# Per-batch LoRA conditioning and routed LoRA FFN folded to rank 16, run over batch pairs with hand-placed semaphores on five engines

A Trainium2 kernel in raw Bass, reviewed for correctness before it was run.

## The reference

~~~python
import numpy as np
import jax
import jax.numpy as jnp
def _softmax(x, axis=-1):
    return jax.nn.softmax(x, axis=axis)
def _gelu(x):
    return jax.nn.gelu(x, approximate=True)
def _silu(x):
    return jax.nn.silu(x)
def _sigmoid(x):
    return jax.nn.sigmoid(x)
def _layernorm(x, axis=-1, eps=1e-05):
    m = jnp.mean(x, axis=axis, keepdims=True)
    v = jnp.var(x, axis=axis, keepdims=True)
    return (x - m) / jnp.sqrt(v + eps)
def _scatter_add(tgt, idx, src, axis=0):
    return tgt.at[idx].add(src)
def _segment_sum(src, seg, n):
    return jax.ops.segment_sum(src, seg, n)
kernel_name = 'mk_adaln_ffn_d1_seqx_r2_6c5863'
def setup_inputs(seed: int=0):
    np.random.seed(seed)
    _w = jnp.asarray
    def _rec_inputs():
        import jax
        import jax.numpy as jnp
        _rk = jax.random.key(seed)
        x = -0.000125 + 0.9999 * jax.random.normal(jax.random.fold_in(_rk, 1), (8, 512, 2048), jnp.float32)
        _lenS = 512 - jax.random.randint(jax.random.fold_in(_rk, 7), (8,), 0, max(1, 512 // 4) + 1, jnp.int32)
        _lenS2 = 512 - jax.random.randint(jax.random.fold_in(_rk, 8), (8,), 0, max(1, 512 // 4) + 1, jnp.int32)
        itok_B_3_7 = jax.random.randint(jax.random.fold_in(_rk, 11), (8,), 3, 8, jnp.int32)
        return (x, itok_B_3_7)
    x, itok_B_3_7 = _rec_inputs()
    def _L0_cond_setup():
        import jax, jax.numpy as jnp
        import numpy as np
        RANK = 16
        ALPHA = 16.0
        SCALING = ALPHA / RANK
        N_ADAPTERS = 8
        IN_F = 2048
        OUT_F = 2048
        BATCH = 4
        SEQ = 1024
        key = jax.random.key(seed)
        kx, ka, kb, ki = jax.random.split(key, 4)
        x = jax.random.normal(kx, (BATCH, SEQ, IN_F), dtype=jnp.float32)
        A = jax.random.normal(ka, (N_ADAPTERS, OUT_F, RANK), dtype=jnp.float32) * 0.02
        B = jax.random.normal(kb, (N_ADAPTERS, RANK, IN_F), dtype=jnp.float32) * 0.02
        adapter_ids = jax.random.randint(ki, (BATCH,), 0, N_ADAPTERS, dtype=jnp.int32)
        return {'x': x, 'A': A, 'B': B, 'adapter_ids': adapter_ids}
    _L0_cond_all = _L0_cond_setup()
    _L0_cond_in = {k: v for k, v in _L0_cond_all.items() if k in ('A', 'B')}
    del _L0_cond_all
    def _L0_ffn_setup():
        import jax, jax.numpy as jnp
        import numpy as np
        import math
        B, S, IN, OUT = (4, 1024, 2048, 2048)
        E, R, K = (8, 64, 128)
        SCALE = 64.0 / 64.0
        MULTIPLIER = 1.0
        key = jax.random.key(seed)
        ks = jax.random.split(key, 6)
        return {'x': jax.random.normal(ks[0], (B, S, IN), jnp.float32), 'W_org': jax.random.normal(ks[1], (OUT, IN), jnp.float32) * 0.02, 'lora_down': jax.random.normal(ks[2], (E, IN, R), jnp.float32) * 0.02, 'lora_up': jax.random.normal(ks[3], (E, R, OUT), jnp.float32) * 0.02, 'lora_keys': jax.random.normal(ks[4], (E, K), jnp.float32), 'Wq': jax.random.normal(ks[5], (K, IN), jnp.float32) * 0.02}
    _L0_ffn_all = _L0_ffn_setup()
    _L0_ffn_in = {k: v for k, v in _L0_ffn_all.items() if k in ('W_org', 'lora_down', 'lora_up', 'lora_keys', 'Wq')}
    del _L0_ffn_all
    return {'x': x, 'itok_B_3_7': itok_B_3_7, 'L0_cond_A': _L0_cond_in['A'], 'L0_cond_B': _L0_cond_in['B'], 'L0_ffn_W_org': _L0_ffn_in['W_org'], 'L0_ffn_lora_down': _L0_ffn_in['lora_down'], 'L0_ffn_lora_up': _L0_ffn_in['lora_up'], 'L0_ffn_lora_keys': _L0_ffn_in['lora_keys'], 'L0_ffn_Wq': _L0_ffn_in['Wq']}
def reference(x, itok_B_3_7, L0_cond_A, L0_cond_B, L0_ffn_W_org, L0_ffn_lora_down, L0_ffn_lora_up, L0_ffn_lora_keys, L0_ffn_Wq):
    import jax
    import jax.numpy as jnp
    def _L0_cond_ref(x, A, B, adapter_ids):
        import jax, jax.numpy as jnp
        import numpy as np
        RANK = 16
        ALPHA = 16.0
        SCALING = ALPHA / RANK
        N_ADAPTERS = 8
        IN_F = 2048
        OUT_F = 2048
        BATCH = 4
        SEQ = 1024
        B_sel = B[adapter_ids]
        A_sel = A[adapter_ids]
        Bx = jnp.einsum('bni,bri->bnr', x, B_sel)
        out = jnp.einsum('bnr,bor->bno', Bx, A_sel)
        return out * SCALING
    def _L0_ffn_ref(x, W_org, lora_down, lora_up, lora_keys, Wq):
        import jax, jax.numpy as jnp
        import numpy as np
        import math
        B, S, IN, OUT = (4, 1024, 2048, 2048)
        E, R, K = (8, 64, 128)
        SCALE = 64.0 / 64.0
        MULTIPLIER = 1.0
        base = jnp.einsum('bsi,oi->bso', x, W_org)
        q = jnp.einsum('bi,ki->bk', x.mean(axis=1), Wq)
        scores = jnp.einsum('bk,ek->be', q, lora_keys) / math.sqrt(K)
        coeffs = jax.nn.softmax(scores, axis=-1)
        h = jnp.einsum('bsi,eir->bser', x, lora_down)
        delta = jnp.einsum('be,bser,ero->bso', coeffs, h, lora_up)
        return base + delta * (SCALE * MULTIPLIER)
    x = x + _L0_ffn_ref(_L0_cond_ref(x, L0_cond_A, L0_cond_B, itok_B_3_7), L0_ffn_W_org, L0_ffn_lora_down, L0_ffn_lora_up, L0_ffn_lora_keys, L0_ffn_Wq)
    return x
_drawn_inputs = setup_inputs
def setup_inputs(seed=0):
    import zlib
    import numpy as np
    out = dict(_drawn_inputs(seed))
    spreads = {}
    factors = {'L0_ffn_lora_down': 8.0, 'L0_ffn_lora_up': 8.0, 'L0_ffn_lora_keys': 8.0, 'L0_ffn_Wq': 8.0}
    for name, (base, spread) in spreads.items():
        noise = np.random.default_rng([zlib.crc32(name.encode()), seed]).standard_normal(out[name].shape)
        drawn = base * np.exp(spread * noise) if base else spread * noise
        out[name] = jnp.asarray(drawn.astype(out[name].dtype))
    for name, factor in factors.items():
        out[name] = (out[name] * factor).astype(out[name].dtype)
    return out
~~~

## The kernel

A first version; none has passed the check yet.

The kernel folds each batch's adapter matrix into `W_org`, `lora_down` and `Wq`, so the layer becomes a rank-16 product per batch. The pooled rank-16 activation gives the softmax coefficients, which weight the folded LoRA path and add it to the folded base weight. Both rank-16 factors are split into three bf16 parts, and eight of the nine part products are packed into one K=128 bf16 matmul per output chunk. Batch pairs alternate between two halves of `xs`, so loads, the next pair's projection and stores overlap the current pair's updates.

~~~python
import concourse.bass as bass
from concourse import mybir
from contextlib import ExitStack
F32 = mybir.dt.float32
BF16 = mybir.dt.bfloat16
ALU = mybir.AluOpType
ACT = mybir.ActivationFunctionType
AX = mybir.AxisListType
P = 128
PRODUCTS = ((0, 0), (0, 1), (1, 0), (0, 2), (2, 0), (1, 1), (1, 2), (2, 1))
def lora_ffn(nc, x, ids, a_tab, b_tab, w_cat, up, keys_t, ident, sel_x, sel_m, y):
    NB, _, _, S = x.shape
    C = x.shape[2]
    R = a_tab.shape[3]
    O = up.shape[2]
    ER = w_cat.shape[2] - O - P
    KE = ER // P
    E = keys_t.shape[1]
    K = keys_t.shape[0]
    NA = a_tab.shape[0]
    PAIRS = NB // 2
    OJ = O // S
    CW = w_cat.shape[2]
    WCH = 2
    WP = C // WCH
    WRING = 3
    XP = 4
    XC = C // XP
    LAST = PAIRS - 1
    SCORE_SCALE = 1.0 / (S * float(K) ** 0.5)
    NPROD = len(PRODUCTS)
    assert NPROD * R == P and 2 * R * OJ == P and E // 2 == KE
    ctx = ExitStack()
    with ctx:
        def sb(name, shape, dt):
            return ctx.enter_context(nc.sbuf_tensor(name, shape, dt))
        def pb(name, shape, dt=F32):
            return ctx.enter_context(nc.psum_tensor(name, shape, dt))
        def sem(name):
            return ctx.enter_context(nc.semaphore(name))
        xs = sb("xs", [P, 4 * C * S], F32)
        xv = xs[:, :].rearrange("p (s c t) -> p s c t", s=4, c=C)
        up_sb = sb("up_sb", [P, KE, O], F32)
        pw = sb("pw", [P, PAIRS, S], F32)
        gt = sb("gt", [P, KE, NB * R], F32)
        b_all = sb("b_all", [P, NB, C * R], F32)
        b_cur = [sb(f"b_cur{i}", [P, C * R], F32) for i in range(2)]
        scratch = sb("scratch", [P, C * P], F32)
        a_ord = scratch[:, :].rearrange("p (c m) -> p c m", c=C)
        m_slots = [scratch[:, i * C * P // 2:(i + 1) * C * P // 2].bitcast(BF16) for i in range(2)]
        x_part = [[sb(f"x_part{i}_{k}", [R, S], BF16) for k in range(3)] for i in range(2)]
        x_rest = sb("x_rest", [R, S], F32)
        x_slots = [sb(f"x_slots{i}", [P, S], BF16) for i in range(2)]
        m_rest = sb("m_rest", [P, S], F32)
        m_part = [sb(f"m_part{k}", [P, S], BF16) for k in range(3)]
        g_scaled = sb("g_scaled", [P, KE, 2, R], F32)
        selx_sb = sb("selx_sb", [R, 3, P], BF16)
        selm_sb = sb("selm_sb", [P, 3, 2, P], BF16)
        ident_sb = m_part[0][:, :].bitcast(F32)[:, 0:P]
        wat_sb = m_part[1][:, :].bitcast(F32)[:, 0:NB * R]
        keys_sb = sb("keys_sb", [P, E], F32)
        ka = sb("ka", [R, NB, E], F32)
        ones = sb("ones", [R, P], F32)
        x_sum = [sb(f"x_sum{i}", [R, 1], F32) for i in range(2)]
        sum_wide = [sb(f"sum_wide{i}", [R, P], F32) for i in range(2)]
        smax = sb("smax", [P, 2], F32)
        sdif = sb("sdif", [P, 2, E], F32)
        sexp = sb("sexp", [P, 2, E], F32)
        ssum = sb("ssum", [P, 2], F32)
        srec = sb("srec", [P, 2], F32)
        coef = sdif
        a_raw = xs[:, C * S:C * S + NB * C * R].rearrange("p (b c r) -> p b c r", b=NB, c=C)
        w_ring = xs[:, 2 * C * S:2 * C * S + WRING * WCH * CW].rearrange(
            "p (n c m) -> p n c m", n=WRING, c=WCH)
        bx_ps = [pb(f"bx_ps{i}", [P, S]) for i in range(2)]
        m_ps = pb("m_ps", [P, S])
        sel_ps = [pb(f"sel_ps{i}", [P, S]) for i in range(2)]
        y_ps = [pb(f"y_ps{i}", [P, S]) for i in range(3)]
        NY = len(y_ps)
        p_ps = [y_ps[0], y_ps[1], y_ps[2], sel_ps[0]]
        g_ps, wat_ps = sel_ps[1], m_ps
        const_in = sem("const_in")
        a_in = sem("a_in")
        b_in = sem("b_in")
        up_in = sem("up_in")
        w_in = [sem(f"w_in{i}") for i in range(WRING)]
        x_in = [[sem(f"x_in{i}_{k}") for k in range(XP)] for i in range(2)]
        stored = [[sem(f"stored{i}_{k}") for k in range(XP)] for i in range(2)]
        ones_set = sem("ones_set")
        a_ordered = sem("a_ordered")
        w_used = sem("w_used")
        g_copied = sem("g_copied")
        wat_copied = sem("wat_copied")
        pw_act = sem("pw_act")
        pw_dve = sem("pw_dve")
        gt_mm = sem("gt_mm")
        ka_mm = sem("ka_mm")
        gt_copied = sem("gt_copied")
        ka_copied = sem("ka_copied")
        b_ready = [sem(f"b_ready{i}") for i in range(2)]
        bx_done = [sem(f"bx_done{i}") for i in range(2)]
        x1_done = [sem(f"x1_done{i}") for i in range(2)]
        wide_done = [sem(f"wide_done{i}") for i in range(2)]
        xr_done = [sem(f"xr_done{i}") for i in range(2)]
        x2_done = [sem(f"x2_done{i}") for i in range(2)]
        x3_done = [sem(f"x3_done{i}") for i in range(2)]
        xsel_mm = [sem(f"xsel_mm{i}") for i in range(2)]
        x_slots_done = [sem(f"x_slots_done{i}") for i in range(2)]
        scores_mm = sem("scores_mm")
        max_done = sem("max_done")
        dif_done = sem("dif_done")
        exp_done = sem("exp_done")
        sum_done = sem("sum_done")
        rec_done = sem("rec_done")
        coef_done = sem("coef_done")
        g_scaled_done = sem("g_scaled_done")
        delta_mm = sem("delta_mm")
        mf_done = sem("mf_done")
        m1_done = sem("m1_done")
        mr_done = sem("mr_done")
        m2_done = sem("m2_done")
        m3_done = sem("m3_done")
        msel_mm = sem("msel_mm")
        m_slots_done = sem("m_slots_done")
        y_mm = sem("y_mm")
        y_added = sem("y_added")
        block = ctx.enter_context(nc.Block())
        def slot_of(pair, i):
            return (pair % 2) * 2 + i
        def chunks(pair, i, c, n=1):
            return xs[:, bass.ds((slot_of(pair, i) * C + c) * S, n * S)]
        @block.sync
        def _(sp):
            def load_x(pair, i):
                for k in range(XP):
                    sp.dma_start(chunks(pair, i, k * XC, XC),
                                 x_rows(x, pair, i, k)).then_inc(x_in[i][k], 16)
            def x_rows(t, pair, i, k):
                return t[bass.ds(pair * 2 + i, 1), :, k * XC:(k + 1) * XC, :].rearrange(
                    "b p c t -> (b p) (c t)")
            adapter = [sp.value_load(ids[0:1, b:b + 1], min_val=0, max_val=NA - 1) for b in range(NB)]
            for b in range(NB):
                sp.dma_start(a_raw[:, b, :, :].rearrange("p c r -> p (c r)"),
                             a_tab[bass.ds(adapter[b], 1), :, :, :].rearrange("a p c r -> (a p) (c r)")
                             ).then_inc(a_in, 16)
            def load_w(n):
                sp.dma_start(w_ring[:, n % WRING, :, :].rearrange("p c m -> p (c m)"),
                             w_cat[:, n * WCH:(n + 1) * WCH, :].rearrange("p c m -> p (c m)")
                             ).then_inc(w_in[n % WRING], 16)
            load_w(0)
            for dst, src in ((ident_sb, ident), (keys_sb[:, :], keys_t),
                             (selx_sb[:, :, :], sel_x), (selm_sb[:, :, :, :], sel_m)):
                sp.dma_start(dst, src).then_inc(const_in, 16)
            for b in range(NB):
                sp.dma_start(b_all[:, b, :],
                             b_tab[bass.ds(adapter[b], 1), :, :, :].rearrange("a p c r -> (a p) (c r)")
                             ).then_inc(b_in, 16)
            for n in range(1, WP):
                if n >= WRING:
                    sp.wait_ge(w_used, n - WRING + 1)
                load_w(n)
            load_x(0, 0)
            sp.wait_ge(a_ordered, NB)
            load_x(0, 1)
            sp.dma_start(up_sb[:, :, :], up).then_inc(up_in, 16)
            sp.wait_ge(w_used, WP)
            for i in range(2):
                for k in range(XP):
                    sp.wait_ge(x_in[i][k], 16)
                load_x(1, i)
            def store(pair, i, k):
                sp.wait_ge(y_added, pair * (2 * C) + (i * C + (k + 1) * XC))
                sp.dma_start(x_rows(y, pair, i, k), chunks(pair, i, k * XC, XC)).then_inc(stored[i][k], 16)
            def reload(pair, i, k):
                sp.wait_ge(stored[i][k], pair * 16 + 16)
                sp.wait_ge(x_in[i][k], pair * 16 + 32)
                sp.dma_start(chunks(pair, i, k * XC, XC),
                             x_rows(x, pair + 2, i, k)).then_inc(x_in[i][k], 16)
            for g in range(PAIRS):
                for k in range(XP):
                    store(g, 0, k)
                for k in range(XP):
                    store(g, 1, k)
                    if g < PAIRS - 2:
                        reload(g, 0, k)
                if g < PAIRS - 2:
                    for k in range(XP):
                        reload(g, 1, k)
            for i in range(2):
                for k in range(XP):
                    sp.wait_ge(stored[i][k], 16 * PAIRS)
        @block.tensor
        def _(pe):
            pe.wait_ge(a_ordered, NB)
            for n in range(WP):
                pe.wait_ge(w_in[n % WRING], 16 * (n // WRING + 1))
                for cc in range(WCH):
                    c = n * WCH + cc
                    w = w_ring[:, n % WRING, cc, :]
                    on = dict(start=(c == 0), stop=(c == C - 1))
                    for j in range(OJ):
                        nc.tensor.matmul(p_ps[j][:, :], a_ord[:, c, :], w[:, j * S:(j + 1) * S], **on)
                    nc.tensor.matmul(g_ps[:, :], a_ord[:, c, :], w[:, O:O + ER], **on)
                    last = nc.tensor.matmul(wat_ps[:, 0:NB * R], w[:, O + ER:CW], a_ord[:, c, :], **on)
                last.then_inc(w_used, 1)
            def bx(pair, i, first, end):
                if first == 0:
                    pe.wait_ge(b_ready[i], pair + 1)
                for c in range(first, end):
                    if c % XC == 0:
                        pe.wait_ge(x_in[i][c // XC], pair * 16 + 16)
                    mm = nc.tensor.matmul(bx_ps[i][0:R, :], b_cur[i][:, c * R:(c + 1) * R],
                                          chunks(pair, i, c), start=(c == 0), stop=(c == C - 1))
                if end == C:
                    mm.then_inc(bx_done[i], 1)
            bx(0, 0, 0, C)
            pe.wait_ge(const_in, 16 * 4)
            pe.wait_ge(g_copied, 1)
            for k in range(KE):
                mm = nc.tensor.transpose(g_ps[:, k * P:(k + 1) * P], m_rest[:, k * P:(k + 1) * P],
                                         ident_sb)
            mm.then_inc(gt_mm, 1)
            pe.wait_ge(wat_copied, 1)
            for b in range(NB):
                mm = nc.tensor.matmul(wat_ps[0:R, b * E:(b + 1) * E], wat_sb[:, b * R:(b + 1) * R],
                                      keys_sb[:, :], start=True, stop=True)
            mm.then_inc(ka_mm, 1)
            bx(0, 1, 0, C)
            pe.wait_ge(pw_act, 2 * PAIRS)
            pe.wait_ge(pw_dve, 2 * PAIRS)
            pe.wait_ge(gt_copied, 1)
            pe.wait_ge(ka_copied, 1)
            pe.wait_ge(up_in, 16)
            def select_x(pair, i):
                pe.wait_ge(x3_done[i], pair + 1)
                for k in range(3):
                    mm = nc.tensor.matmul(sel_ps[i][:, :], selx_sb[:, k, :], x_part[i][k][:, :],
                                          start=(k == 0), stop=(k == 2))
                mm.then_inc(xsel_mm[i], 1)
            def scores(pair):
                for i in range(2):
                    pe.wait_ge(wide_done[i], pair + 1)
                    mm = nc.tensor.matmul(m_ps[:, i * E:(i + 1) * E], sum_wide[i][:, :],
                                          ka[:, bass.ds(pair * 2 + i, 1), :].rearrange("r b e -> r (b e)"),
                                          start=True, stop=True)
                mm.then_inc(scores_mm, 1)
            def delta(pair):
                pe.wait_ge(g_scaled_done, pair * 2 + 2)
                for k in range(KE):
                    for j in range(OJ):
                        mm = nc.tensor.matmul(m_ps[2 * R * j:2 * R * (j + 1), :],
                                              g_scaled[:, k, :, :].rearrange("p i r -> p (i r)"),
                                              up_sb[:, k, j * S:(j + 1) * S],
                                              start=(k == 0), stop=(k == KE - 1))
                mm.then_inc(delta_mm, 1)
            def select_m(pair):
                pe.wait_ge(m3_done, pair + 1)
                for i in range(2):
                    for j in range(OJ):
                        n = i * OJ + j
                        if n < 2:
                            pe.wait_ge(x_slots_done[n], pair + 1)
                        else:
                            pe.wait_ge(m_slots_done, pair * 2 * OJ + n - 1)
                        for k in range(3):
                            rows = slice(2 * R * j, 2 * R * (j + 1))
                            mm = nc.tensor.matmul(sel_ps[n % 2][:, :], selm_sb[rows, k, i, :],
                                                  m_part[k][rows, :], start=(k == 0), stop=(k == 2))
                        mm.then_inc(msel_mm, 1)
            def update(pair, n):
                i, c = n // C, n % C
                if c % 4 == 0:
                    pe.wait_ge(m_slots_done, pair * 2 * OJ + i * OJ + c // 4 + 1)
                if n >= NY:
                    pe.wait_ge(y_added, pair * 2 * C + n - NY + 1)
                nc.tensor.matmul(y_ps[n % NY][:, :], m_slots[i][:, c * P:(c + 1) * P],
                                 x_slots[i][:, :], start=True, stop=True).then_inc(y_mm, 1)
            def head(pair):
                select_x(pair, 0)
                scores(pair)
                select_x(pair, 1)
            with pe.Fori(0, LAST) as g:
                head(g)
                bx(g + 1, 0, 0, C)
                delta(g)
                bx(g + 1, 1, 0, 5)
                select_m(g)
                done = 5
                for n in range(2 * C):
                    update(g, n)
                    if n % 3 == 2 and done < C:
                        bx(g + 1, 1, done, done + 1)
                        done += 1
                bx(g + 1, 1, done, C)
            head(LAST)
            delta(LAST)
            select_m(LAST)
            for n in range(2 * C):
                update(LAST, n)
        @block.scalar
        def _(act):
            act.wait_ge(w_used, WP)
            for j in range(OJ // 2):
                for g in range(PAIRS):
                    nc.scalar.copy(pw[2 * R * j:2 * R * (j + 1), g, :],
                                   p_ps[j][2 * R * g:2 * R * (g + 1), :]).then_inc(pw_act, 1)
            act.wait_ge(ones_set, 1)
            def x_parts(pair, i):
                act.wait_ge(bx_done[i], pair + 1)
                nc.scalar.activation(x_part[i][0][:, :], bx_ps[i][0:R, :], ACT.Copy,
                                     accum_out=x_sum[i][:, :]).then_inc(x1_done[i], 1)
                act.wait_ge(x1_done[i], pair + 1)
                nc.scalar.mul(sum_wide[i][:, :], ones[:, :], x_sum[i][:, :]).then_inc(wide_done[i], 1)
                act.wait_ge(xr_done[i], pair + 1)
                nc.scalar.copy(x_part[i][1][:, :], x_rest[:, :]).then_inc(x2_done[i], 1)
            def x_to_slots(pair, i):
                act.wait_ge(xsel_mm[i], pair + 1)
                nc.scalar.copy(x_slots[i][:, :], sel_ps[i][:, :]).then_inc(x_slots_done[i], 1)
            def exponentials(pair):
                act.wait_ge(dif_done, pair + 1)
                nc.scalar.activation(sexp[:, :, :], sdif[:, :, :], ACT.Exp,
                                     scale=SCORE_SCALE).then_inc(exp_done, 1)
            def m_parts(pair):
                act.wait_ge(mf_done, pair + 1)
                nc.scalar.copy(m_part[0][:, :], m_rest[:, :]).then_inc(m1_done, 1)
                act.wait_ge(mr_done, pair + 1)
                nc.scalar.copy(m_part[1][:, :], m_rest[:, :]).then_inc(m2_done, 1)
            def m_to_slots(pair):
                for n in range(2 * OJ):
                    act.wait_ge(msel_mm, pair * 2 * OJ + n + 1)
                    nc.scalar.copy(m_slots[n // OJ][:, (n % OJ) * S:(n % OJ + 1) * S],
                                   sel_ps[n % 2][:, :]).then_inc(m_slots_done, 1)
            x_parts(0, 0)
            x_parts(0, 1)
            with act.Fori(0, LAST) as g:
                x_to_slots(g, 0)
                x_to_slots(g, 1)
                exponentials(g)
                x_parts(g + 1, 0)
                m_parts(g)
                m_to_slots(g)
                x_parts(g + 1, 1)
            x_to_slots(LAST, 0)
            x_to_slots(LAST, 1)
            exponentials(LAST)
            m_parts(LAST)
            m_to_slots(LAST)
        @block.vector
        def _(dve):
            nc.vector.memset(ones[:, :], 1.0).then_inc(ones_set, 1)
            dve.wait_ge(a_in, 16 * NB)
            for b in range(NB):
                nc.vector.tensor_copy(a_ord[:, :, b * R:(b + 1) * R], a_raw[:, b, :, :]).then_inc(a_ordered, 1)
            dve.wait_ge(w_used, WP)
            nc.vector.tensor_copy(m_rest[:, :], g_ps[:, :]).then_inc(g_copied, 1)
            nc.vector.tensor_copy(wat_sb, wat_ps[:, 0:NB * R]).then_inc(wat_copied, 1)
            for j in range(OJ // 2, OJ):
                for g in range(PAIRS):
                    nc.vector.tensor_copy(pw[2 * R * j:2 * R * (j + 1), g, :],
                                          p_ps[j][2 * R * g:2 * R * (g + 1), :]).then_inc(pw_dve, 1)
            def x_rests(pair, i):
                dve.wait_ge(x1_done[i], pair + 1)
                nc.vector.tensor_tensor(x_rest[:, :], bx_ps[i][0:R, :], x_part[i][0][:, :],
                                        ALU.subtract).then_inc(xr_done[i], 1)
                dve.wait_ge(x2_done[i], pair + 1)
                nc.vector.tensor_tensor(x_part[i][2][:, :], x_rest[:, :], x_part[i][1][:, :],
                                        ALU.subtract).then_inc(x3_done[i], 1)
                dve.wait_ge(x3_done[i], pair + 1)
            def coefficients(pair):
                dve.wait_ge(scores_mm, pair + 1)
                s = m_ps[:, 0:2 * E].rearrange("p (i e) -> p i e", i=2)
                nc.vector.reduce_max(smax[:, :], s, AX.X).then_inc(max_done, 1)
                dve.wait_ge(max_done, pair + 1)
                nc.vector.tensor_tensor(sdif[:, :, :], s, smax[:, :].unsqueeze(2).broadcast_to([P, 2, E]),
                                        ALU.subtract).then_inc(dif_done, 1)
                dve.wait_ge(exp_done, pair + 1)
                nc.vector.reduce_sum(ssum[:, :], sexp[:, :, :], AX.X).then_inc(sum_done, 1)
                dve.wait_ge(sum_done, pair + 1)
                nc.vector.reciprocal(srec[:, :], ssum[:, :]).then_inc(rec_done, 1)
                dve.wait_ge(rec_done, pair + 1)
                nc.vector.tensor_tensor(coef[:, :, :], sexp[:, :, :], srec[:, :].unsqueeze(2).broadcast_to([P, 2, E]),
                                        ALU.mult).then_inc(coef_done, 1)
                dve.wait_ge(coef_done, pair + 1)
                ce = coef[:, :, :].rearrange("p i (k h) -> p k i h", h=2)
                for h in range(2):
                    rows = slice(h * P // 2, (h + 1) * P // 2)
                    g_in = gt[rows, :, bass.ds(pair * (2 * R), 2 * R)].rearrange("p k (i r) -> p k i r", i=2)
                    nc.vector.tensor_tensor(g_scaled[rows, :, :, :], g_in,
                                            ce[rows, :, :, h].unsqueeze(3).broadcast_to([P // 2, KE, 2, R]),
                                            ALU.mult).then_inc(g_scaled_done, 1)
            def m_rests(pair):
                dve.wait_ge(delta_mm, pair + 1)
                nc.vector.tensor_tensor(m_rest[:, :], m_ps[:, :],
                                        pw[:, bass.ds(pair, 1), :].rearrange("p g t -> p (g t)"),
                                        ALU.add).then_inc(mf_done, 1)
                dve.wait_ge(m1_done, pair + 1)
                nc.vector.tensor_tensor(m_rest[:, :], m_rest[:, :], m_part[0][:, :],
                                        ALU.subtract).then_inc(mr_done, 1)
                dve.wait_ge(m2_done, pair + 1)
                nc.vector.tensor_tensor(m_part[2][:, :], m_rest[:, :], m_part[1][:, :],
                                        ALU.subtract).then_inc(m3_done, 1)
            def add_updates(pair):
                for n in range(2 * C):
                    dve.wait_ge(y_mm, pair * 2 * C + n + 1)
                    xc = chunks(pair, n // C, n % C)
                    nc.vector.tensor_tensor(xc, y_ps[n % NY][:, :], xc, ALU.add).then_inc(y_added, 1)
            dve.wait_ge(gt_mm, 1)
            nc.vector.tensor_copy(gt[:, :, :].rearrange("p k m -> p (k m)"), g_ps[:, :]).then_inc(gt_copied, 1)
            dve.wait_ge(ka_mm, 1)
            nc.vector.tensor_copy(ka[:, :, :].rearrange("r b e -> r (b e)"),
                                  wat_ps[0:R, 0:NB * E]).then_inc(ka_copied, 1)
            x_rests(0, 0)
            x_rests(0, 1)
            dve.wait_ge(gt_copied, 1)
            dve.wait_ge(pw_act, 2 * PAIRS)
            dve.wait_ge(pw_dve, 2 * PAIRS)
            with dve.Fori(0, LAST) as g:
                coefficients(g)
                x_rests(g + 1, 0)
                m_rests(g)
                add_updates(g)
                x_rests(g + 1, 1)
            coefficients(LAST)
            m_rests(LAST)
            add_updates(LAST)
        @block.gpsimd
        def _(pool):
            def b_to_place(pair, i):
                nc.gpsimd.tensor_copy(b_cur[i][:, :],
                                      b_all[:, bass.ds(pair * 2 + i, 1), :].rearrange("p b m -> p (b m)")
                                      ).then_inc(b_ready[i], 1)
            pool.wait_ge(b_in, 16 * NB)
            for i in range(2):
                b_to_place(0, i)
            with pool.Fori(1, PAIRS) as g:
                for i in range(2):
                    pool.wait_ge(bx_done[i], g + 0)
                    b_to_place(g, i)
def kernel(**inputs):
    import numpy as np
    import ml_dtypes
    import concourse.bacc as bacc
    from concourse.bass_utils import run_bass_kernel_spmd
    x = np.asarray(inputs["x"])
    ids = np.asarray(inputs["itok_B_3_7"])
    A = np.asarray(inputs["L0_cond_A"])
    B = np.asarray(inputs["L0_cond_B"])
    W = np.asarray(inputs["L0_ffn_W_org"])
    down = np.asarray(inputs["L0_ffn_lora_down"])
    up = np.asarray(inputs["L0_ffn_lora_up"])
    keys = np.asarray(inputs["L0_ffn_lora_keys"])
    Wq = np.asarray(inputs["L0_ffn_Wq"])
    NB, S, D = x.shape
    NA, R = A.shape[0], A.shape[2]
    C = D // P
    E, _, RE = down.shape
    K = Wq.shape[0]
    def by_chunk(t):
        return t.reshape(C, P, -1).transpose(1, 0, 2)
    sel_x = np.zeros((R, 3, P), ml_dtypes.bfloat16)
    sel_m = np.zeros((P, 3, 2, P), ml_dtypes.bfloat16)
    for s, (mp, xp) in enumerate(PRODUCTS):
        for r in range(R):
            sel_x[r, xp, s * R + r] = 1
            for i in range(2):
                sel_m[i * R + r::2 * R, mp, i, s * R + r] = 1
    arrays = {
        "x": x.reshape(NB, S, C, P).transpose(0, 3, 2, 1),
        "ids": ids.reshape(1, NB),
        "a_tab": A.reshape(NA, C, P, R).transpose(0, 2, 1, 3),
        "b_tab": B.reshape(NA, R, C, P).transpose(0, 3, 2, 1),
        "w_cat": np.concatenate([by_chunk(W.T), by_chunk(down.transpose(1, 0, 2).reshape(D, E * RE)),
                                 by_chunk(Wq.T)], axis=2),
        "up": up.reshape(E * RE // P, P, D).transpose(1, 0, 2),
        "keys_t": keys.T,
        "ident": np.eye(P, dtype=np.float32),
        "sel_x": sel_x,
        "sel_m": sel_m,
    }
    nc = bacc.Bacc("TRN2", target_bir_lowering=False, num_devices=1)
    args = {}
    for name in arrays:
        arrays[name] = np.ascontiguousarray(arrays[name])
        args[name] = nc.dram_tensor(f"in_{name}", arrays[name].shape,
                                    mybir.dt.from_np(arrays[name].dtype), kind="ExternalInput").ap()
    out = nc.dram_tensor("out_y", (NB, P, C, S), F32, kind="ExternalOutput").ap()
    lora_ffn(nc, *args.values(), out)
    r = run_bass_kernel_spmd(nc, [{f"in_{n}": a for n, a in arrays.items()}], core_ids=[0])
    y = r.results[0]["out_y"]
    return y.transpose(0, 3, 2, 1).reshape(NB, S, D)
~~~

## The check

The check is the build for the chip, then a run in the instruction-level simulator with its race detector on. The run must end, and the outputs must be finite and agree with the reference within bounds. The ways it can end:

A. it passes
B. a data race: two accesses to the same memory (SBUF, PSUM or DRAM) that nothing orders, a PSUM bank conflict among them
C. a semaphore race: a wait that different increments can meet, or an increment or clear that is not ordered with a wait and can change what the wait sees
D. deadlock or hang: instructions wait on each other for ever, whether the build finds the cycle, the simulator stops, or the run times out
E. NaN or inf turns up in an output or on the way
F. wrong values: finite, but they differ from the reference by more than the check allows
G. a read of memory that was never written or still holds another tile's data, or an access out of bounds
H. the build refuses the kernel: no space, an operand or instruction that the hardware rules do not allow, or a check of the builder such as low-precision accumulation
I. the chip stops the program with an error

## The review, before the run

**Aliases in `xs`.** Slots hold 8192 floats. `a_raw` is [8192, 10240) in slot 1, and `load_x(0, 1)` follows `sp.wait_ge(a_ordered, NB)`. `w_ring` is [16384, 32512) in slots 2 and 3, and `load_x(1, i)` follows `sp.wait_ge(w_used, WP)`. `reload` waits for the store and for the previous load on the same `x_in`, so no semaphore has two loads in flight. PE's `pair * 16 + 16` therefore names one load. Stores of pairs 2 and 3 may overlap on `stored`, but only the total, 64, is awaited. Safe.

**Other aliases.** `a_ord` and `m_slots` share `scratch`. ACT writes after `msel_mm`, which follows PE's projections and the previous pair's updates. `ident_sb` and `wat_sb` sit in `m_part` and are consumed before `delta_mm` leads to `m_parts(0)`. `coef = sdif` is written after `exp_done`. Safe.

**PSUM.** Eight full banks are allocated.
- `bx_ps[i]` is rewritten after `select_x` waited on `x3_done[i]`, which follows the ACT and DVE reads.
- `sel_ps`: in `select_m`, n<2 waits on `x_slots_done[n]`; n≥2 waits for `pair*8+n-1`, the copy of n-2. The next pair's `select_x` follows `update`, which waited for all eight copies.
- `y_ps`: n≥3 waits for `pair*32+n-2`, the add of n-3. For n<3 in a later pair no `y_added` wait exists, but `select_x(g+1, 1)` needs `x3_done[1]`, issued by DVE after all of `add_updates(g)`. Ordered.
- `m_ps`: `scores` follows `ka_copied` or the last `m3_done`; `delta` follows `g_scaled_done`, after DVE's score reads.
- ACT and DVE read different banks in the prologue; on `bx_ps`, DVE waits for `x1_done`.

**Interleaved groups.** `delta` opens four groups in one bank, k outer and j inner, each on its own 32 partitions. The Trainium skill, "PSUM — Partial Sum Buffer", gives the start flag's clearing as bank × written quadrant, so they stay independent. Small multi-start writes (`scores`, `ka`) never accumulate.

**Counts.** `pw_act` and `pw_dve` reach 8 each. `const_in` reaches 64. `g_scaled_done` rises by 2 per pair. In the update loop, n%3==2 occurs ten times, so `done` goes 5 to 15 and `bx(g + 1, 1, done, C)` still has one matmul to carry `bx_done`.

**Progress.** In a trip, `bx(g+1,0)` precedes `delta`, so `x_rests(g+1,0)` cannot block `m_rests(g)`. `x_rests(g+1,1)` comes after the adds, and the last `bx(g+1,1)` chunk needs none of it. Reloads depend only on an earlier trip's adds. No cycle found.

**Small buffers.** `x_rest` is shared by both members of a pair, but `x_rests` ends on `x3_done` and ACT's read is covered by `x2_done`. `b_cur[i]` is replaced after `bx_done[i] >= g`. `sum_wide` and `x_part` are overwritten only after PE's reads. Same-engine reads of fresh results all have waits.

**Layouts and numerics.** e = 2k+h matches `rows` of 64. `pw` rows 32j+16i+r match `delta` and `sel_m`. `SCORE_SCALE` covers both the mean and sqrt(K). The omitted (2,2) product is negligible. Every byte read is written first.

**Space.** Named tensors total 212,672 bytes per partition, about 212,800 with 32-byte padding. The limit is about 208 KiB. It fits, with almost nothing over.

**Least trusted place.** The build: `m_ps[2 * R * j:...]` and `selm_sb[rows, k, i, :]` put operands at partition 96 with no explicit tile position. The Trainium skill, "TensorE: Matmul & The Clock Gate", allows 0/32/64/96, so the chip rule is met and only the builder's inference is open. `value_load` straight from DRAM and the many register expressions in the loops are lesser build doubts.

Chances: A 0.63, B 0.06, C 0.03, D 0.03, E 0.01, F 0.04, G 0.02, H 0.17, I 0.01.

Forecast: A

## The result

The version passed the check.

## Why

The only run shown is the passing check. No earlier try and no run with a part left out is shown, so the reasons below come from the code. Each slip named is not run.

**Output banks, `y_ps`.** For n of 3 or more, `pe.wait_ge(y_added, pair * 2 * C + n - NY + 1)` waits for the add of n-3. The first three updates of a pair have no such wait. In pair 0 they follow PE's waits on `pw_act` and `pw_dve`. In a later pair they are covered because `head` runs `select_x(pair, 1)`, which waits on `x3_done[1]`. DVE posts that from `x_rests(g + 1, 1)`, placed after `add_updates(g)`. The waits on `g_scaled_done` in `delta` and on `m3_done` in `select_m` carry the same order, since DVE posts both after the earlier pair's adds. Moving that call ahead of `add_updates(g)` would make DVE wait on `x1_done[1]`, which follows `bx_done[1]`. PE finishes that projection only between and after updates that wait for DVE's adds, so the engines would deadlock.

**`sel_ps`.** `pe.wait_ge(m_slots_done, pair * 2 * OJ + n - 1)` is the copy of n-2, the last user of the same bank. One less would let PE write under ACT's read. The next pair's `select_x` comes after the last `update`, which has waited for all eight copies.

**Four open groups in `m_ps`.** `delta` runs k outside j, so all four groups start before any continues. Each writes its own 32 partitions, one quadrant, so one start leaves the other groups' written bits alone. On a chip, two groups in one quadrant could lose the first partial sum and give finite wrong values. Scores and delta share this bank: `delta` waits for `g_scaled_done`, which follows DVE's score reads, and the next `scores` follows `m3_done`.

**Shared SBUF.** `a_raw` ends at 10240 inside slot 1, and its overwrite waits for `a_ordered`. `w_ring` ends at 32512 inside slots 2 and 3, and its overwrite waits for `w_used`. `m_rest` first holds G for the transposes. DVE rewrites it only after `delta_mm`, later in PE's order. Its subtraction in place waits on `m1_done`, which ACT posts after reading it.

**Input halves.** `reload` waits for the store of the old data and for `x_in[i][k]` at `pair * 16 + 32`, so each semaphore has one load in flight. DVE never waits on `x_in` itself; `y_mm` carries that order, since PE projected the chunk before updating it.

**Progress.** Ten of the 32 updates satisfy `n % 3 == 2`, so `done` reaches 15. The closing `bx(g + 1, 1, done, C)` still issues the matmul that raises `bx_done`. If `done` reached 16 there, `mm` would be unbound at build time.

**Numbers.** The 0/1 selectors copy bf16 parts without rounding. Eight products times rank 16 fill K=128, and only (2, 2) is dropped. `e = 2k + h` matches the 64-row halves of `gt`, and `SCORE_SCALE` carries both the mean and the square root of K.

**Space and operands.** The build accepted tensors that the review counts at 212,672 bytes per partition, and matmul operands starting at partition 96.

The pass does not settle how large the error is against the bounds, how many bytes the allocator left, or which waits could be dropped.

## On a chip

The Trainium skill, "ScalarE: Activation LUTs", describes `Exp` as a table fit with measured errors up to 165 ULP. Nothing shown says whether the simulator uses that fit, so the softmax coefficients on a chip may differ slightly. Engine timing and the run time on a chip are not shown either.

## The review in hindsight

The forecast was right. The deciding step was closing the reuse that has no wait of its own: "For n<3 in a later pair no `y_added` wait exists, but `select_x(g+1, 1)` needs `x3_done[1]`, issued by DVE after all of `add_updates(g)`." Stopping at the missing wait would have led to a forecast of a data race. The count of ten interleaved projections and the quadrant argument for `delta` closed two more tempting suspicions.

The place named as least trusted, the build's handling of operands at partition 96, turned out to hold, as did the nearly full SBUF. The 0.17 on a refusal was fair, because neither could be settled from the code alone.

One omission is real but harmless. The list of shared buffers leaves out the first life of `m_rest`, where DVE writes G, PE transposes it, and `m_rests` later overwrites it. The order does hold, through `g_copied` and then `delta_mm`, but the review did not state it.

## What to carry to other kernels

In a hand-synchronised kernel that reuses a PSUM bank across loop trips, check the first uses of each trip separately. The wait that covers the steady state may not apply to them, and the order may come from another engine's program order several steps away.

Where several accumulation groups are open in one bank, list the quadrants each writes before judging the start flags. On trn2 a start clears the written bits of the whole bank over the quadrants that its own matmul writes.
